# A change to a kernel

A Trainium2 kernel in raw Bass. Each change is traced through the code before it is run; then its result is given, and at the end why.

## The inputs

From the reference program:

~~~python
kernel_name = 'mk_adj_ffn_d1_adj_256_29fe9d'
_drawn_inputs = setup_inputs
def setup_inputs(seed: int = 0):
    np.random.seed(seed)
    _w = jnp.asarray
    def _rec_inputs():
        import jax
        import jax.numpy as jnp
        _gk = jax.random.key(seed)
        x = -0.0005207 + 1.001 * jax.random.normal(jax.random.fold_in(_gk, 1), (8192, 256), jnp.float32)
        _a = jax.random.bernoulli(jax.random.fold_in(_gk, 2), 0.000488281, (8192, 8192))
        adj = _a.astype(jnp.int32)
        return x, adj
    x, adj = _rec_inputs()
    def _L0_gnn_setup():
        import jax, jax.numpy as jnp
        import numpy as np
        ALPHA = 0.2
        MASK_VAL = -9000000000000000.0
        key = jax.random.key(seed)
        k1, k2, k3, k4 = jax.random.split(key, 4)
        N, Fin, Fout = (8192, 256, 256)
        h = jax.random.normal(k1, (N, Fin), dtype=jnp.float32)
        adj = jax.random.randint(k2, (N, N), 0, 2, dtype=jnp.int32)
        W = jax.random.normal(k3, (Fin, Fout), dtype=jnp.float32) * 0.06
        a = jax.random.normal(k4, (2 * Fout, 1), dtype=jnp.float32) * 0.06
        return {'h': h, 'adj': adj, 'W': W, 'a': a}
    _L0_gnn_all = _L0_gnn_setup()
    _L0_gnn_in = {k: v for k, v in _L0_gnn_all.items() if k in ('W', 'a', )}
    del _L0_gnn_all
    def _L0_ffn_setup():
        import jax, jax.numpy as jnp
        import numpy as np
        B, K, D = (512, 16, 256)
        E = 32
        H = int(D * 0.25)
        key = jax.random.key(seed)
        ks = jax.random.split(key, 7)
        d_rs = D ** (-0.5)
        h_rs = H ** (-0.5)
        x = jax.random.normal(ks[0], (B, K, D), dtype=jnp.float32)
        router_w = jax.random.uniform(ks[1], (E, D), jnp.float32, -d_rs, d_rs)
        router_b = jax.random.uniform(ks[2], (E,), jnp.float32, -d_rs, d_rs)
        W1 = jax.random.uniform(ks[3], (E, D, H), jnp.float32, -h_rs, h_rs)
        b1 = jax.random.uniform(ks[4], (E, H), jnp.float32, -h_rs, h_rs)
        W2 = jax.random.uniform(ks[5], (E, H, D), jnp.float32, -d_rs, d_rs)
        b2 = jax.random.uniform(ks[6], (E, D), jnp.float32, -d_rs, d_rs)
        return {'x': x, 'router_w': router_w, 'router_b': router_b, 'W1': W1, 'b1': b1, 'W2': W2, 'b2': b2}
    _L0_ffn_all = _L0_ffn_setup()
    _L0_ffn_in = {k: v for k, v in _L0_ffn_all.items() if k in ('router_w', 'router_b', 'W1', 'b1', 'W2', 'b2', )}
    del _L0_ffn_all
    return {
        "x": x,
        "adj": adj,
        "L0_gnn_W": _L0_gnn_in["W"],
        "L0_gnn_a": _L0_gnn_in["a"],
        "L0_ffn_router_w": _L0_ffn_in["router_w"],
        "L0_ffn_router_b": _L0_ffn_in["router_b"],
        "L0_ffn_W1": _L0_ffn_in["W1"],
        "L0_ffn_b1": _L0_ffn_in["b1"],
        "L0_ffn_W2": _L0_ffn_in["W2"],
        "L0_ffn_b2": _L0_ffn_in["b2"],
    }
def setup_inputs(seed=0):
    import zlib
    import numpy as np
    out = dict(_drawn_inputs(seed))
    spreads = {}
    factors = {'L0_ffn_b1': 6.415}
    for name, (base, spread) in spreads.items():
        noise = np.random.default_rng([zlib.crc32(name.encode()), seed]).standard_normal(out[name].shape)
        drawn = base * np.exp(spread * noise) if base else spread * noise
        out[name] = jnp.asarray(drawn.astype(out[name].dtype))
    for name, factor in factors.items():
        out[name] = (out[name] * factor).astype(out[name].dtype)
    return out
~~~

## The kernel

This version passes the check below. Parts that the changes do not touch are left out, as marked.

~~~python
import concourse.bass as bass
from concourse import mybir
from collections import namedtuple
from contextlib import ExitStack
P = 128
D = 256
DH = D // P
E = 32
H = 64
ROW = 260
Q = 4
TOP = 8
# ... lines 13 to 18 left out
GROUP = 8
# ... lines 20 to 24 left out
def gat_moe(nc, x, adj, gW, ga, rw, rb, W1, b1, W2, b2, out, table, region):
    f32, i32, u32 = mybir.dt.float32, mybir.dt.int32, mybir.dt.uint32
    bf16, f8 = mybir.dt.bfloat16, mybir.dt.float8e4
    ALU, ACT, AX = mybir.AluOpType, mybir.ActivationFunctionType, mybir.AxisListType
    N = x.shape[0]
    NS = N // P
    LAG = NS // GROUP
# ... lines 32 to 34 left out
    SPAN = N + 2 * P
    BLOCKS = NS + E - 1
    NULL_ROW = E // 2 * SPAN
    assert RING % 2 == 0 and 2 * GROUP >= GROUP + GATHERS and BLOCKS // RING <= E and LAG % 2 == 0 and NS % (2 * GROUP) == 0 and NS >= LAG + 4 and 3 * RING <= BLOCKS <= P
    ctx = ExitStack()
    with ctx:
        def sb(name, shape, dt=f32):
            return ctx.enter_context(nc.sbuf_tensor(name, shape, dt))
        def ps(name, shape, dt=f32):
            return ctx.enter_context(nc.psum_tensor(name, shape, dt))
        def sem(name):
            return ctx.enter_context(nc.semaphore(name))
        ident = sb("ident", [P, P])
        ones_f = sb("ones_f", [P, P])
        ones_b = sb("ones_b", [P, P], bf16)
        before = sb("before", [P, P], bf16)
        byte_sign = sb("byte_sign", [P, Q * TOP, KEPT], i32)
        code_base = sb("code_base", [P, Q, TOP, KEPT])
        expert_no = sb("expert_no", [P, E])
# ... lines 54 to 60 stand in the diff
        tail_no = sb("tail_no", [P, KT])
        before_f = sb("before_f", [P, P])
        upto_f = sb("upto_f", [P, P])
        minus_half = sb("minus_half", [P, GROUP])
        part_no = sb("part_no", [P, 1])
        pad_row = sb("pad_row", [P, ROW])
        w_aug = sb("w_aug", [P, DH, D + 2])
        w_raw = sb("w_raw", [P, DH, D])
        w_t = sb("w_t", [P, DH, D])
# ... lines 70 to 89 left out
        raw_all = sb("raw_all", [P, Q * C], i32)
# ... lines 91 to 94 left out
        bits = sb("bits", [P, Q * TOP, KEPT], i32)
# ... lines 96 to 142 left out
        count = sb("count", [P, E])
        c2 = sb("c2", [P, E])
        c3 = sb("c3", [P, E])
        posf = sb("posf", [P, 1])
        posu = [sb(f"posu{i}", [P, 1], u32) for i in range(2)]
        nbi = sb("nbi", [P, E], i32)
        nbj = sb("nbj", [P, E], i32)
        nbf = sb("nbf", [P, E])
        cum = [sb(f"cum{i}", [P, E]) for i in range(2)]
        le = sb("le", [P, E])
# ... lines 153 to 159 stand in the diff
        scores = raw_all[:, :].bitcast(f32)
        adj_block = sb("adj_block", [P, P], i32)
        dsum = sb("dsum", [P, NS])
        dacc = sb("dacc", [P, D])
        flagc = sb("flagc", [P, 2])
        flag_i = sb("flag_i", [1, 2], i32)
        xb = [sb(f"xb{i}", [P, ROW]) for i in range(RING)]
        xnb = [sb(f"xnb{i}", [P, D]) for i in range(2)]
# ... lines 168 to 185 left out
        consts = sem("consts")
# ... lines 187 to 233 left out
        sc_out = [sem(f"sc_out{i}") for i in range(2)]
        v_flag = sem("v_flag")
        pe_flag = sem("pe_flag")
        d_in = sem("d_in")
        d_wh = sem("d_wh")
        d_v = sem("d_v")
        d_pe = sem("d_pe")
        d_a = sem("d_a")
# ... lines 242 to 248 stand in the diff
        a_xb = sem("a_xb")
        v_w2 = sem("v_w2")
        a_w1 = sem("a_w1")
        pe_h = sem("pe_h")
        a_hT = sem("a_hT")
        pe_y = sem("pe_y")
        v_y = sem("v_y")
        y_out = [sem(f"y_out{i}") for i in range(2)]
        VP = 8
        VE = 9
        VD = 8
        VS = 5
        VT = 4
        NONE_WORD = -float(_word_of_signs(0xB8B8B8B8))
        def groups(eng, step):
            def pair(i):
                for par in range(2):
                    step(i * 2 + par, par, i, i * 2 + par > 0, i * 2 + par + 1 < LAG)
            pair(0)
            if LAG > 4:
                with eng.Fori(1, LAG // 2 - 1) as i:
                    for par in range(2):
                        step(i * 2 + par, par, i, True, True)
            if LAG > 2:
                pair(LAG // 2 - 1)
        def does(u):
            return Does(ahead=u + LAG + 1 < NS, search=u + LAG < NS, attend=u < NS, fetch=u + 1 < NS, prepare=u + 2 < NS, load=0 <= u < NS,
                        post=1 <= u < NS + 1, place=2 <= u < NS + 2)
        def rounds(eng, step):
            def peeled(u0, u1):
                for u in range(u0, u1):
                    step(u, u % 2, does(u))
            def loop(u0, u1):
                if u1 > u0:
                    with eng.Fori(u0 // 2, u1 // 2) as i:
                        for par in range(2):
# ... lines 285 to 292 stand in the diff
                for par in range(2):
# ... lines 294 to 301 stand in the diff
        def blocks_loop(eng, stages):
            def step(i, r, turn):
                for stage, lag in stages:
                    if not isinstance(i, int) or 0 <= i - lag < BLOCKS:
                        stage(i - lag, (r - lag) % RING, turn if lag <= r else turn - 1)
            eng.wait_ge(v_plan, PLAN_STEPS)
            eng.nop(nofuse=True)
            steps = eng.value_load(steps_i[0:1, 0:1], min_val=1, max_val=BLOCKS + TAIL)
            for r in range(RING):
                step(r, r, 0)
            with eng.Fori(1, TURNS) as turn:
                with eng.If(steps > turn * RING):
                    for r in range(RING):
                        step(turn * RING + r, r, turn)
            with eng.If(steps > TURNS * RING):
                for i in range(TURNS * RING, BLOCKS + TAIL):
# ... lines 318 to 330 stand in the diff
            def load_group(g, par, i):
                sp.wait_ge(v_xn, g * GROUP + GROUP)
                sp.nop(nofuse=True)
                sp.dma_start(xg[par][:, :, :],
                             x[bass.ds(g * GROUP * P, GROUP * P), :].rearrange("(r p) d -> p r d", p=P)
                             ).then_inc(xg_in[par], 16)
            def load_strip(t):
                for q in range(Q):
                    sp.wait_ge(a_sg, t * Q + q + 1)
                    sp.nop(nofuse=True)
                    sp.dma_start(raw[q], adj[bass.ds(t * P, P), q * C:(q + 1) * C]).then_inc(raw_in[q], 16)
            def load_x(v, par):
                sp.wait_ge(v_post, v * VP + 3)
                sp.nop(nofuse=True)
                sp.dma_start(xr[par][:, :], x[bass.ds(v * P, P), :]).then_inc(xr_in[par], 16)
# ... lines 346 to 349 left out
            load_strip(LAG)
# ... lines 351 to 368 left out
            def step(u, par, do):
                if do.ahead:
                    load_strip(u + LAG + 1)
                if do.load:
                    load_x(u, par)
                if isinstance(u, int) and u >= NS - 2:
# ... lines 375 to 378 left out
            flag = sp.value_load(flag_i[0:1, 0:1], min_val=0, max_val=4 * P)
            with sp.If(flag > 0):
                def dense(t, par):
                    with sp.Fori(0, NS) as b:
                        sp.wait_ge(d_v, t * DV_STRIP + b * DV_A + 1)
                        sp.nop(nofuse=True)
                        sp.dma_start(adj_block[:, :], adj[bass.ds(t * P, P), bass.ds(b * P, P)]).then_inc(d_in, 16)
                        sp.wait_ge(d_in, (t * NS + b) * 16 + 16)
                        sp.nop(nofuse=True)
                    with sp.Fori(0, NS) as b:
                        sp.wait_ge(d_v, t * DV_STRIP + NS * DV_A + 2 + b * 2 + 1)
                        sp.nop(nofuse=True)
                        sp.dma_start(G[0][:, 0, :], table[bass.ds(b * P, P), :]).then_inc(d_wh, 16)
                        sp.wait_ge(d_wh, (t * NS + b) * 16 + 16)
                        sp.nop(nofuse=True)
                    sp.wait_ge(v_post, (t + NS) * VP + 3)
                    sp.nop(nofuse=True)
                    sp.dma_start(xr[par][:, :], x[bass.ds(t * P, P), :]).then_inc(xr_in[par], 16)
                dense_strips(sp, dense)
                sp.wait_ge(sc_out[0], 16 * NS)
# ... lines 399 to 410 stand in the diff
            sp.wait_ge(sc_out[0], 8 * NS)
            sp.nop(nofuse=True)
            sp.wait_ge(sc_out[1], 8 * NS)
            sp.nop(nofuse=True)
            def load_block(b, r, turn):
                row = sp.value_load(plan_i[0:1, bass.ds(b, 1)], min_val=0, max_val=NULL_ROW)
                sp.wait_ge(v_y, b + 1)
                sp.nop(nofuse=True)
                sp.dma_start(xb[r][:, :], region[bass.ds(row, P), :]).then_inc(xb_in[r], 16)
            blocks_loop(sp, [(load_block, 0)])
        @block.gpsimd
        def _(pool):
            pool.memset(ones_f[:, :], 1.0).then_inc(consts, 1)
            pool.memset(ones_b[:, :], 1.0).then_inc(consts, 1)
            pool.memset(ident[:, :], 0.0).then_inc(consts, 1)
            pool.memset(minus_half[:, :], -0.5).then_inc(consts, 1)
            pool.wait_ge(consts, 4)
            pool.nop(nofuse=True)
            pool.affine_select(out=ident[:, :], in_=ident[:, :], compare_op=ALU.not_equal, fill=1.0, base=0,
                               pattern=[[-1, P]], channel_multiplier=1).then_inc(consts, 1)
            pool.affine_select(out=before[:, :], in_=ones_b[:, :], compare_op=ALU.is_gt, fill=0.0, base=0,
                               pattern=[[1, P]], channel_multiplier=-1).then_inc(consts, 1)
            pool.affine_select(out=before_f[:, :], in_=ones_f[:, :], compare_op=ALU.is_gt, fill=0.0, base=0,
                               pattern=[[1, P]], channel_multiplier=-1).then_inc(consts, 1)
            pool.affine_select(out=upto_f[:, :], in_=ones_f[:, :], compare_op=ALU.is_ge, fill=0.0, base=0,
                               pattern=[[1, P]], channel_multiplier=-1).then_inc(consts, 1)
            pool.iota(slot_no[:, :], [[1, P]], base=0, channel_multiplier=0,
                      allow_small_or_imprecise_dtypes=True).then_inc(consts, 1)
            pool.iota(row_code[:, :], [[1, P]], base=1, channel_multiplier=0,
                      allow_small_or_imprecise_dtypes=True).then_inc(consts, 1)
            pool.iota(tail_no[:, :], [[1, KT]], base=0, channel_multiplier=0,
                      allow_small_or_imprecise_dtypes=True).then_inc(consts, 1)
            for par in range(2):
                pool.iota(tail_row[par][:, KT + 2:KT + 3], [[0, 1]], base=1, channel_multiplier=1,
                          allow_small_or_imprecise_dtypes=True).then_inc(consts, 1)
            pool.iota(code_base[:, :, :, :], [[-C, Q], [0, TOP], [-1, KEPT]], base=N, channel_multiplier=0,
# ... lines 447 to 454 stand in the diff
            pool.iota(token_no[:, :], [[P, NS]], base=0, channel_multiplier=1,
                      allow_small_or_imprecise_dtypes=True).then_inc(consts, 1)
            pool.iota(part_no[:, :], [[0, 1]], base=0, channel_multiplier=1,
                      allow_small_or_imprecise_dtypes=True).then_inc(consts, 1)
            pool.wait_ge(v_const, 6)
            pool.nop(nofuse=True)
            for par in range(2):
                pool.dma_start(table[N:N + 1, par * (ROW // 2):(par + 1) * (ROW // 2)],
                               pad_row[0:1, 0:ROW // 2]).then_inc(tab_out[par], 16)
# ... lines 464 to 468 left out
            pool.dma_start(region[NULL_ROW:NULL_ROW + P, :], pad_row[:, :]).then_inc(null_out, 16)
            last_row = pool.to_reg(N - 1)
            mean_row = pool.to_reg(N)
            last_region_row = pool.to_reg(NULL_ROW - 1)
            def group(g, par, i, behind, ahead):
# ... lines 474 to 477 left out
                pool.dma_start(table[bass.ds(g * GROUP * P, GROUP * P), :].rearrange("(r p) d -> p r d", p=P),
# ... lines 479 to 483 left out
            pool.wait_ge(v_s, LAG)
            pool.nop(nofuse=True)
            pool.wait_ge(tab_out[0], 16 + 8 * LAG)
            pool.nop(nofuse=True)
            pool.wait_ge(tab_out[1], 16 + 8 * LAG)
# ... lines 489 to 491 left out
            def gather(par, k0, k1, done):
                for k in range(k0, k1):
                    pool.indirect_dma_start(
                        out=G[par][:, k, :], out_offset=None, in_=table[:, :],
                        in_offset=bass.IndirectOffsetOnAxis(ap=idx[par][:, k:k + 1], axis=0),
                        bounds_check=mean_row if k == 0 else last_row, oob_is_err=False).then_inc(done[par], 16)
# ... lines 498 to 506 left out
            def scatter(w, par):
                pool.wait_ge(v_place, w * VE + VE + VE)
                pool.nop(nofuse=True)
                pool.indirect_dma_start(
                    out=region[:, :], out_offset=bass.IndirectOffsetOnAxis(ap=posu[par][:, 0:1], axis=0),
# ... lines 512 to 526 left out
                    inverse_std(u - 1, 1 - par)
                if do.place:
                    scatter(u - 2, par)
            rounds(pool, step)
            pool.wait_ge(v_flag, 6)
            pool.nop(nofuse=True)
            flag = pool.value_load(flag_i[0:1, 0:1], min_val=0, max_val=4 * P)
            with pool.If(flag > 0):
                def dense(t, par):
# ... lines 536 to 542 stand in the diff
                pool.indirect_dma_start(
                    out=out[:, :], out_offset=bass.IndirectOffsetOnAxis(ap=tok[r % 2][:, 0:1], axis=0),
                    in_=yb[r % 2][:, :], in_offset=None, bounds_check=last_row, oob_is_err=False
                ).then_inc(y_out[r % 2], 16)
            steps = blocks_loop(pool, [(store_block, TAIL)])
            with pool.If(steps > TURNS * RING):
                pool.wait_ge(y_out[0], 16 * ((BLOCKS + 1) // 2))
                pool.nop(nofuse=True)
                pool.wait_ge(y_out[1], 16 * (BLOCKS // 2))
                pool.nop(nofuse=True)
            with pool.If(steps < TURNS * RING + 1):
                for par in range(2):
                    rows_out = pool.value_load(steps_i[0:1, 1 + par:2 + par], min_val=16, max_val=16 * BLOCKS)
# ... lines 556 to 558 left out
        def _(act):
# ... lines 560 to 569 left out
            def transposes(s, r):
# ... lines 571 to 573 left out
                for h in range(DH):
                    act.activation(xT[r % 2][:, h, :], psXn[r % 2][:, h * P:(h + 1) * P], ACT.Copy,
                                   accum_out=xsum[:, h, bass.ds(s, 1)]).then_inc(a_xT, 1)
# ... lines 577 to 601 left out
                act.activation(pr[:, :], ee[:, :], ACT.Exp, bias=nmx[:, 0:1], accum_out=den[:, 0:1]).then_inc(a_p, 1)
            def count_tail(u, par):
                act.wait_ge(pe_slot, u + 1)
                act.wait_ge(v_dec, u * VD + VD)
                act.activation(tail_sign[par][:, :], keys[:, bass.ds(u, 1), KD:K].rearrange("p o k -> p (o k)"), ACT.Sign,
                               accum_out=tails[:, bass.ds(u, 1)]).then_inc(a_tail, 1)
                act.activation(tail_row[par][:, 0:KT], keys[:, bass.ds(u, 1), KD:K].rearrange("p o k -> p (o k)"),
                               ACT.Copy).then_inc(a_tail, 1)
            for q in range(Q):
# ... lines 611 to 616 stand in the diff
                if do.post:
                    attention_sum(u - 1, 1 - par)
                if do.ahead:
                    signs(u + LAG + 1, 1 - par, 0)
                if do.attend:
                    softmax_exp(u)
                if do.post:
                    elu_exp(u - 1)
                if do.ahead:
                    signs(u + LAG + 1, 1 - par, 1)
                    signs(u + LAG + 1, 1 - par, 2)
                if do.post:
# ... lines 629 to 634 stand in the diff
            with act.If(flag > 0):
                def dense(t, par):
                    with act.Fori(0, NS) as b:
                        act.wait_ge(d_v, t * DV_STRIP + NS * DV_A + 2 + b * 2 + 1)
                        act.activation(diag[:, 1, :], scores[:, bass.ds(b * P, P)], ACT.Exp, bias=nmx[:, 0:1],
                                       accum_out=dsum[:, bass.ds(b, 1)]).then_inc(d_a, 1)
                    act.wait_ge(d_v, (t + 1) * DV_STRIP + 1)
                    act.wait_ge(v_post, (t + NS) * VP + 2 * VP)
                    act.activation(hh[:, :], dacc[:, :], ACT.Copy, scale=rden[0][:, 0:1]).then_inc(a_h, 1)
# ... lines 644 to 650 stand in the diff
                               ACT.Copy).then_inc(a_xb, 1)
            def copy_w1(b, r, turn):
                e = act.value_load(plan_i[0:1, bass.ds(b + P, 1)], min_val=0, max_val=E - 1)
                if not isinstance(b, int) or b >= 2:
                    act.wait_ge(a_hT, b - 1)
                act.activation(b1_b[r % 2][:, :], b1_t[:, bass.ds(e, 1)], ACT.Copy)
                act.activation(w1_b[r % 2][:, :, 0:H],
                               w1_sb[:, bass.ds(e, 1), :, :].rearrange("p o h n -> p (o h) n"), ACT.Copy).then_inc(a_w1, 1)
# ... lines 659 to 663 left out
            act.wait_ge(v_plan, PLAN_STEPS)
            blocks_loop(act, [(copy_xT, 1), (hidden, 2), (copy_w1, 0)])
        @block.vector
        def _(v):
# ... lines 668 to 675 left out
            v.memset(most_words[:, :], NONE_WORD).then_inc(v_const, 1)
            v.memset(pad_row[:, 0:D + 2], 0.0)
            v.memset(pad_row[:, D + 2:ROW], NO_TOKEN)
            v.memset(pen[:, :], 0.0)
            v.memset(mean_sb[:, :], 0.0)
            for par in range(2):
                v.memset(x1[par][:, :], 0.0)
                v.memset(hT[par][:, :], 1.0)
# ... lines 684 to 690 stand in the diff
                v.tensor_copy(w_t[:, h, :], psT[:, 0:D]).then_inc(v_w, 1)
            for h in range(DH):
                v.tensor_copy(w_aug[:, h, 0:D], w_raw[:, h, :]).then_inc(v_w, 1)
            for h in range(DH):
                v.wait_ge(pe_w, DH + 1)
                v.tensor_copy(w_aug[:, h, D:D + 2], psL[:, 2 * h:2 * h + 2]).then_inc(v_w, 1)
            v.wait_ge(pe_w, DH + 2)
            v.tensor_copy(rw_t[:, :, :], psC[:, 0:DH * E].rearrange("p (h e) -> p h e", h=DH)).then_inc(v_w, 1)
# ... lines 699 to 708 left out
            def decode_words(t):
                v.wait_ge(v_find, t * Q + Q + 2 * Q)
                v.tensor_tensor(bits[:, :, :],
                                top_word[:, :, :].rearrange("p q n -> p (q n)").bitcast(i32).unsqueeze(2).to_broadcast([P, Q * TOP, KEPT]),
                                byte_sign[:, :, :], ALU.bitwise_and).then_inc(v_dec, 1)
                v.scalar_tensor_tensor(out=code[:, :].rearrange("p (n r) -> p n r", r=KEPT),
                                       in0=top_pos[:, :, :].rearrange("p q n -> p (q n)").unsqueeze(2).to_broadcast([P, Q * TOP, KEPT]),
                                       scalar=-float(KEPT),
                                       in1=code_base[:, :, :, :].rearrange("p q n r -> p (q n) r"),
                                       op0=ALU.mult, op1=ALU.add).then_inc(v_dec, 1)
                v.tensor_tensor(most_words[:, :], most_words[:, :], top_word[:, :, TOP - 1], ALU.max).then_inc(v_dec, 1)
            def decode_keys(t):
                at = t * VD
                v.wait_ge(v_dec, at + 3)
                v.scalar_tensor_tensor(out=key[:, :], in0=bits[:, :, :].rearrange("p n r -> p (n r)"), scalar=0.0,
                                       in1=code[:, :], op0=ALU.is_equal, op1=ALU.mult).then_inc(v_dec, 1)
            def decode_first(t):
                at = t * VD
                v.wait_ge(v_dec, at + 4)
                v.nop(nofuse=True)
                v.max(key16[:, 0:TOP], key[:, :]).then_inc(v_dec, 1)
            def decode_rest(t):
                at = t * VD
                v.wait_ge(v_dec, at + 5)
                v.nop(nofuse=True)
                v.match_replace(key2[:, :], key16[:, 0:TOP], key[:, :], 0.0).then_inc(v_dec, 1)
            def decode_second(t):
                at = t * VD
                v.wait_ge(v_dec, at + 6)
                v.nop(nofuse=True)
                v.max(key16[:, TOP:K], key2[:, :]).then_inc(v_dec, 1)
            def decode_keep(t):
                at = t * VD
                v.wait_ge(v_dec, at + 7)
                v.tensor_copy(keys[:, bass.ds(t, 1), :], key16[:, :].unsqueeze(1)).then_inc(v_dec, 1)
# ... lines 744 to 748 left out
            def group_variances(g):
# ... lines 750 to 754 left out
                v.tensor_scalar(ve[:, :], mv[:, :, 1], EPS, None, ALU.add).then_inc(v_var, 1)
            def normalise(g, par, r):
# ... lines 757 to 760 left out
                v.tensor_scalar(xn[r % 2][:, :], xg[par][:, r, :], mv[:, r, 0:1], rs[:, r:r + 1],
                                ALU.subtract, ALU.mult).then_inc(v_xn, 1)
# ... lines 763 to 767 left out
            def prepare(g, par, i, behind, ahead):
# ... lines 769 to 798 left out
                v.tensor_copy(s2[:, bass.ds(g * GROUP, GROUP)], table_rows_sb[par][:, :, D])
                v.tensor_copy(s1[:, bass.ds(g * GROUP, GROUP)], table_rows_sb[par][:, :, D + 1]).then_inc(v_s, 1)
# ... lines 801 to 805 left out
            decode_words(LAG - 1)
            decode_keys(LAG - 1)
            v.wait_ge(a_xT, 2 * NS + 4)
            v.tensor_reduce(xmean[:, :], xsum[:, :, :], AX.X, ALU.add).then_inc(v_w, 1)
            v.wait_ge(v_w, 3 * DH + 2)
            v.tensor_scalar(xmean[:, :], xmean[:, :], 1.0 / N, None, ALU.mult).then_inc(v_w, 1)
            decode_first(LAG - 1)
            decode_rest(LAG - 1)
            decode_second(LAG - 1)
            v.wait_ge(pe_w, DH + 3)
            v.tensor_copy(mean_sb[:, 0:D + 1], psW[0][0:1, 0:D + 1]).then_inc(v_wh, 1)
            v.wait_ge(v_s, LAG)
            decode_keep(LAG - 1)
            def indices(u, par):
                v.wait_ge(v_dec, u * VD + VD)
                v.tensor_scalar(idx[par][:, 0:KD], keys[:, bass.ds(u, 1), 0:KD].rearrange("p o k -> p (o k)"), -1.0, float(N),
                                ALU.mult, ALU.add).then_inc(v_idx, 1)
            def slots_of_rows(u, par):
# ... lines 824 to 828 left out
                if not isinstance(u, int) or u >= 2:
                    v.wait_ge(pe_slot_p, u - 1)
                v.scalar_tensor_tensor(out=to_slot[par][:, :], in0=slot_no[:, :], scalar=tail_row[par][:, KT + 1:KT + 2],
                                       in1=begun[:, :], op0=ALU.is_lt, op1=ALU.mult).then_inc(v_to_slot, 1)
            def rows_of_slots(u, par):
                at = u * VT
                v.wait_ge(pe_slot, u + 3)
                v.tensor_copy(slot_row[par][:, :], psW[0][:, 0:KT + 3]).then_inc(v_slot, 1)
                v.wait_ge(v_slot, at + 1)
                v.scalar_tensor_tensor(out=slot_col[par][:, :], in0=tail_no[:, :], scalar=slot_row[par][:, KT:KT + 1],
                                       in1=part_no[:, 0:1].to_broadcast([P, KT]), op0=ALU.add, op1=ALU.is_equal).then_inc(v_slot, 1)
                v.tensor_scalar(to_row[par][:, :], row_code[:, :], slot_row[par][:, KT + 2:KT + 3], None,
                                ALU.is_equal).then_inc(v_slot, 1)
                v.wait_ge(v_slot, at + 2)
                v.tensor_tensor_reduce(out=slot_pick[:, :], in0=slot_row[par][:, 0:KT], in1=slot_col[par][:, :], scale=1.0,
                                       scalar=0.0, op0=ALU.mult, op1=ALU.add, accum_out=slot_key[:, :]).then_inc(v_slot, 1)
                v.wait_ge(v_slot, at + 4)
                v.tensor_scalar(idx[par][:, KD:KD + 1], slot_key[:, :], -1.0, float(N), ALU.mult, ALU.add).then_inc(v_tail_idx, 1)
            def slot_scores(u, par, i16):
                v.wait_ge(gat[par], i16)
                v.wait_ge(pe_row_s, u)
                v.tensor_scalar(slot_s[:, :], slot_col[par][:, :], G[par][:, KD, D:D + 1], None, ALU.mult).then_inc(v_slot_s, 1)
            def penalties(u):
                v.tensor_scalar(pen[:, 1:K], keys[:, bass.ds(u, 1), 1:K].rearrange("p o k -> p (o k)"), 0.0,
                                MASK_VAL / ALPHA, ALU.is_equal, ALU.mult).then_inc(v_sm, 1)
            def softmax(u, par):
                at = u * VS
                v.wait_ge(v_sm, at + 1)
                v.scalar_tensor_tensor(out=sc[:, 0:KD], in0=G[par][:, 0:KD, D], scalar=s1[:, bass.ds(u, 1)], in1=pen[:, 0:KD],
                                       op0=ALU.add, op1=ALU.add).then_inc(v_sm, 1)
                v.wait_ge(pe_row_s, u + 1)
                v.scalar_tensor_tensor(out=sc[:, KD:K], in0=psW[1][:, 0:KT], scalar=s1[:, bass.ds(u, 1)], in1=pen[:, KD:K],
                                       op0=ALU.add, op1=ALU.add).then_inc(v_sm, 1)
                v.wait_ge(v_sm, at + 3)
                v.scalar_tensor_tensor(out=ee[:, :], in0=sc[:, :], scalar=ALPHA, in1=sc[:, :],
                                       op0=ALU.mult, op1=ALU.max).then_inc(v_sm, 1)
                v.wait_ge(v_sm, at + 4)
                v.tensor_reduce(nmx[:, :], ee[:, :], AX.X, ALU.max, negate=True).then_inc(v_sm, 1)
            def row_weights(u, par):
# ... lines 868 to 871 left out
                v.tensor_tensor(diag[:, 0:KD, :], ident[:, :].unsqueeze(1).to_broadcast([P, KD, P]),
                                pr[:, 0:KD].unsqueeze(2).to_broadcast([P, KD, P]), ALU.mult).then_inc(v_diag, 1)
            def slot_weights(u, par):
                v.wait_ge(pe_slot_p, u + 1)
                v.tensor_tensor_reduce(out=slot_pick[:, :], in0=psW[1][:, 0:KT], in1=slot_col[par][:, :], scale=1.0,
                                       scalar=0.0, op0=ALU.mult, op1=ALU.add, accum_out=slot_p[:, :]).then_inc(v_diag, 1)
                v.wait_ge(v_diag, 3 * u + 2)
                v.tensor_scalar(diag[:, KD, :], to_row[par][:, :], slot_p[:, 0:1], None, ALU.mult).then_inc(v_diag, 1)
# ... lines 880 to 882 left out
            def post_elu(w):
                v.wait_ge(a_ex, w + 1)
                v.scalar_tensor_tensor(out=el[:, :], in0=ex[:, :], scalar=-1.0, in1=hh[:, :],
                                       op0=ALU.add, op1=ALU.max).then_inc(v_post, 1)
            def post_x1(w, par, i16, stored=None):
# ... lines 888 to 891 left out
                v.tensor_tensor(x1[par][:, 0:D], el[:, :], xr[par][:, :], ALU.add).then_inc(v_post, 1)
# ... lines 893 to 899 left out
            def post_variance(w, par, strip):
                v.wait_ge(v_post, w * VP + 2 * VP + 5)
                v.tensor_scalar(ve2[:, :], x1[par][:, D + 1:D + 2], EPS, None, ALU.add).then_inc(v_post, 1)
                v.tensor_copy(x1[par][:, D + 2:D + 3], token_no[:, bass.ds(strip, 1)]).then_inc(v_post, 1)
            def post_norm(w, par):
                v.wait_ge(pl_rs2, w + 1)
                v.tensor_scalar(xn2[:, :], x1[par][:, 0:D], x1[par][:, D:D + 1], x1[par][:, D + 1:D + 2],
                                ALU.subtract, ALU.mult).then_inc(v_post, 1)
# ... lines 908 to 921 left out
            def place_one_hot(w):
                v.wait_ge(v_place, w * VE + VE + 4)
                v.scalar_tensor_tensor(out=oh[:, :], in0=expert_no[:, :], scalar=ef[:, 0:1], in1=direction[:, :],
                                       op0=ALU.is_equal, op1=ALU.mult).then_inc(v_place, 1)
            def place_ranks(w):
                v.wait_ge(pe_cum, w + 1)
                v.tensor_tensor(c2[:, :], psC[:, 0:E], count[:, :], ALU.add).then_inc(v_place, 1)
                v.tensor_tensor(count[:, :], psC[:, E:2 * E], count[:, :], ALU.add).then_inc(v_place, 1)
            def place_pick(w):
                v.wait_ge(v_place, w * VE + VE + 7)
                v.tensor_tensor_reduce(out=c3[:, :], in0=c2[:, :], in1=oh[:, :], scale=1.0, scalar=0.0,
                                       op0=ALU.mult, op1=ALU.add, accum_out=posf[:, :]).then_inc(v_place, 1)
            def place_position(w, par):
                v.wait_ge(v_place, w * VE + VE + 8)
                v.scalar_tensor_tensor(out=posu[par][:, :], in0=posf[:, :], scalar=-1.0, in1=posf[:, :],
                                       op0=ALU.mult, op1=ALU.max).then_inc(v_place, 1)
# ... lines 938 to 961 left out
            def step(u, par, do):
                t, w, y = u + LAG, u - 1, u - 2
# ... lines 964 to 994 left out
                if do.post:
                    post_x1(w, 1 - par, half_up(w, 1 - par), None if isinstance(w, int) and w < 2 else half_done(w, 1 - par))
# ... lines 997 to 1040 left out
            v.scalar_tensor_tensor(out=flag_i[0:1, 0:1], in0=most_tail[:, :], scalar=float(P), in1=psL[0:1, 0:1],
                                   op0=ALU.is_gt, op1=ALU.add).then_inc(v_flag, 1)
            v.wait_ge(v_flag, 6)
            flag = v.value_load(flag_i[0:1, 0:1], min_val=0, max_val=4 * P)
            with v.If(flag > 0):
                v.wait_ge(v_place, NS * VE + VE)
                v.tensor_copy(count[:, :], region_base[:, :])
                v.engine_nop().then_inc(d_v, 1)
                def dense(t, par):
                    A = t * DV_STRIP + 1
                    with v.Fori(0, NS) as b:
                        at = A + b * DV_A
                        v.tensor_scalar(diag[:, 0, :], ident[:, :], s2[:, bass.ds(b, 1)], None, ALU.mult).then_inc(d_v, 1)
                        v.wait_ge(d_in, (t * NS + b) * 16 + 16)
                        v.tensor_scalar(diag[:, 2, :], adj_block[:, :], 0.0, None, ALU.is_gt).then_inc(d_v, 1)
                        v.wait_ge(d_v, at + 2)
                        v.wait_ge(d_pe, t * 3 * NS + b + 1)
                        v.tensor_scalar(diag[:, 3, :], psC[:, 0:P], s1[:, bass.ds(t, 1)], None, ALU.add).then_inc(d_v, 1)
                        v.tensor_scalar(diag[:, 4, :], diag[:, 2, :], -1.0, -MASK_VAL, ALU.add, ALU.mult).then_inc(d_v, 1)
                        v.wait_ge(d_v, at + 4)
                        v.scalar_tensor_tensor(out=diag[:, 5, :], in0=diag[:, 3, :], scalar=ALPHA, in1=diag[:, 3, :],
                                               op0=ALU.mult, op1=ALU.max).then_inc(d_v, 1)
                        v.wait_ge(d_v, at + 5)
                        v.tensor_tensor(diag[:, 6, :], diag[:, 5, :], diag[:, 2, :], ALU.mult).then_inc(d_v, 1)
                        v.wait_ge(d_v, at + 6)
                        v.tensor_tensor(scores[:, bass.ds(b * P, P)], diag[:, 6, :], diag[:, 4, :], ALU.add).then_inc(d_v, 1)
                        v.wait_ge(d_v, at + 7)
                    at = A + NS * DV_A
                    v.tensor_reduce(mx[:, :], scores[:, :], AX.X, ALU.max).then_inc(d_v, 1)
                    v.wait_ge(d_v, at + 1)
                    v.tensor_scalar(nmx[:, :], mx[:, :], -1.0, None, ALU.mult)
                    v.memset(dacc[:, :], 0.0).then_inc(d_v, 1)
                    with v.Fori(0, NS) as b:
# ... lines 1074 to 1076 left out
                        v.tensor_tensor(dacc[:, :], dacc[:, :], psO[0][:, 0:D], ALU.add).then_inc(d_v, 1)
                    v.wait_ge(d_v, at + 2 + 2 * NS)
                    v.tensor_reduce(den[:, :], dsum[:, :], AX.X, ALU.add)
                    v.drain()
                    v.reciprocal(rden[0][:, :], den[:, :]).then_inc(d_v, 1)
                    post_all(t + NS, par, half_up(t, par) + 8 * NS, t)
                dense_strips(v, dense)
            n = 0
            def planned(ins):
                nonlocal n
# ... lines 1087 to 1098 stand in the diff
            src = 0
            for shift in (1, 2, 4, 8, 16):
                v.wait_ge(v_plan, planned(v.tensor_copy(cum[1 - src][:, 0:shift], cum[src][:, 0:shift])))
                v.wait_ge(v_plan, planned(v.tensor_tensor(cum[1 - src][:, shift:E], cum[src][:, shift:E], cum[src][:, 0:E - shift],
                                        ALU.add)))
                src = 1 - src
            v.wait_ge(v_plan, planned(v.tensor_scalar(le[:, :], cum[src][:, :], part_no[:, 0:1], None, ALU.is_le)))
            v.wait_ge(v_plan, planned(v.tensor_reduce(plan[:, 0:1], le[:, :], AX.X, ALU.add)))
            def pick(col, row, of):
                v.wait_ge(v_plan, planned(v.tensor_tensor_reduce(out=le2[:, :], in0=row[:, :], in1=of[:, :], scale=1.0, scalar=0.0,
                                               op0=ALU.mult, op1=ALU.add, accum_out=plan[:, col:col + 1])))
            pick(1, le, nbf)
            v.wait_ge(v_plan, planned(v.tensor_scalar(plan[:, 2:3], plan[:, 1:2], part_no[:, 0:1], -float(P), ALU.subtract, ALU.mult)))
# ... lines 1112 to 1117 stand in the diff
            v.wait_ge(v_plan, planned(v.tensor_tensor(plan[:, 6:7], plan[:, 2:3], plan[:, 4:5], ALU.add)))
            assert n == PLAN_ROWS
            v.wait_ge(v_plan, planned(v.tensor_scalar(steps_f[:, 0:1], cum[src][0:1, E - 1:E], float(TAIL), None, ALU.add)))
            v.wait_ge(v_plan, planned(v.tensor_scalar(turn_of[:, :], expert_no[0:1, :], float(RING), steps_f[:, 0:1],
                                                      ALU.mult, ALU.is_lt)))
            v.wait_ge(v_plan, planned(v.tensor_reduce(steps_f[:, 1:2], turn_of[:, 0:TURNS], AX.X, ALU.add)))
            v.wait_ge(v_plan, planned(v.tensor_copy(steps_i[:, 0:1], steps_f[:, 0:1])))
            for par in range(2):
                stored = (RING - TAIL + 1 - par) // 2
                v.wait_ge(v_plan, planned(v.tensor_scalar(steps_i[:, 1 + par:2 + par], steps_f[:, 1:2], 16.0 * RING / 2,
                                                          16.0 * (stored - RING // 2), ALU.mult, ALU.add)))
            v.wait_ge(pe_plan, 1)
            v.wait_ge(v_plan, planned(v.tensor_copy(plan_i[:, 0:P], psC[0:1, 0:P])))
            v.wait_ge(v_plan, planned(v.tensor_scalar(plan_i[:, P:2 * P], psC[0:1, P:2 * P], float(E - 1), None, ALU.min)))
            assert n == PLAN_STEPS
            def block_norm(b, r, turn):
                v.wait_ge(xb_in[r], turn * 16 + 16)
                if not isinstance(b, int) or b >= 2:
                    v.wait_ge(pe_xb, b - 1)
                v.tensor_scalar(xnb[r % 2][:, :], xb[r][:, 0:D], xb[r][:, D:D + 1], xb[r][:, D + 1:D + 2],
                                ALU.subtract, ALU.mult).then_inc(v_xb, 1)
            def block_rows(b, r, turn):
                v.wait_ge(pe_y, b + 1)
                if not isinstance(b, int) or b > 1:
                    v.wait_ge(y_out[r % 2], (b - r % 2) * 8)
                v.tensor_copy(tok[r % 2][:, :], xb[r][:, D + 2:D + 3])
                v.scalar_tensor_tensor(out=yb[r % 2][:, :], in0=psO[r % 2][:, 0:D], scalar=0.0, in1=xb[r][:, 0:D],
                                       op0=ALU.max, op1=ALU.add).then_inc(v_y, 1)
            def copy_w2(b, r, turn):
                e = v.value_load(plan_i[0:1, bass.ds(b + P, 1)], min_val=0, max_val=E - 1)
                v.tensor_copy(w2_b[r % 2][0:H + 1, :], w2_sb[:, bass.ds(e, 1), :].rearrange("p o n -> p (o n)")).then_inc(v_w2, 1)
            v.wait_ge(ffn_in, 16 * 8)
            blocks_loop(v, [(copy_w2, 2), (block_norm, 0), (block_rows, 3)])
        @block.tensor
        def _(pe):
            pe.sem_inc(pe_xT, 2)
            pe.sem_inc(pe_wh, 2)
            pe.sem_inc(pe_o, 2)
# ... lines 1156 to 1162 stand in the diff
                    pe.wait_ge(v_w, fh)
                    pe.nop(nofuse=True)
                for kh in range(DH):
                    mm = pe.transpose(psT[:, kh * P:(kh + 1) * P], w_raw[:, kh, fh * P:(fh + 1) * P], ident[:, :])
                mm.then_inc(pe_w, 1)
            pe.wait_ge(v_w, DH)
            pe.nop(nofuse=True)
            for kh in range(DH):
# ... lines 1171 to 1208 left out
            def tail_ends(u):
                pe.wait_ge(a_tail, 2 * u + 1)
                if not isinstance(u, int) or u:
                    pe.wait_ge(v_ends, 2 * u - 1)
                pe.nop(nofuse=True)
                pe.matmul(psP[:, 0:1], before_f[:, :], tails[:, bass.ds(u, 1)], start=True, stop=True)
                pe.matmul(psP[:, 1:2], upto_f[:, :], tails[:, bass.ds(u, 1)], start=True, stop=True).then_inc(pe_ends, 1)
            def tail_slots(u, par):
                pe.wait_ge(v_to_slot, u + 1)
                pe.wait_ge(a_tail, 2 * u + 2)
                if not isinstance(u, int) or u:
# ... lines 1220 to 1223 left out
            def tail_scores(u, par):
                pe.wait_ge(v_slot_s, u + 1)
                if not isinstance(u, int) or u:
# ... lines 1227 to 1285 left out
            flag = pe.value_load(flag_i[0:1, 0:1], min_val=0, max_val=4 * P)
            with pe.If(flag > 0):
                def dense(t, par):
                    with pe.Fori(0, NS) as b:
                        pe.wait_ge(d_v, t * DV_STRIP + 1 + b * DV_A + 1)
                        pe.matmul(psC[:, 0:P], ones_f[:, :], diag[:, 0, :], start=True, stop=True).then_inc(d_pe, 1)
                    with pe.Fori(0, NS) as b:
# ... lines 1293 to 1301 left out
            pe.wait_ge(v_plan, PLAN_ROWS)
            pe.nop(nofuse=True)
            for j, col in ((0, 6), (1, 0)):
                mm = pe.matmul(psC[0:1, j * P:(j + 1) * P], plan[:, col:col + 1], ident[:, :], start=True, stop=True)
# ... lines 1306 to 1317 left out
            def block_output(b, r, turn):
                pe.wait_ge(a_hT, b + 1)
                if isinstance(b, int) and b + 2 >= BLOCKS:
# ... lines 1321 to 1327 left out
def _word_of_signs(bits):
    import numpy as np
    return abs(float(np.array([bits], np.uint32).view(np.float32)[0]))
_INS = ["x", "adj", "L0_gnn_W", "L0_gnn_a", "L0_ffn_router_w", "L0_ffn_router_b",
        "L0_ffn_W1", "L0_ffn_b1", "L0_ffn_W2", "L0_ffn_b2"]
def kernel(**inputs):
# ... lines 1334 to 1342 left out
    N = arrays["in_x"].shape[0]
    args.append(nc.dram_tensor("out_x", (N, D), mybir.dt.float32, kind="ExternalOutput").ap())
# ... lines 1345 to 1347 left out
    return run(nc, [arrays], core_ids=[0]).results[0]["out_x"]
~~~

## The check

Each version is built for the chip and then run in the instruction-level simulator with its race detector on. The run must end, and the outputs must be finite and agree with the reference within bounds. A version can fail by a data race, a semaphore race, a deadlock, NaN or inf, wrong values, a read of memory that it has not written, or a refusal by the build. The simulator fills memory that was never written with NaN and refuses most reads of bytes that still belong to an earlier tile.

## Change 1, to the kernel above

~~~diff
--- before.py
+++ after.py
@@ -54,7 +54,7 @@
         region_base = sb("region_base", [P, E])
         direction = sb("direction", [P, E])
         first_block = sb("first_block", [P, E])
-        pad_shift = sb("pad_shift", [P, E])
+        tokens = sb("tokens", [P, E])
         token_no = sb("token_no", [P, NS])
         slot_no = sb("slot_no", [P, P])
         row_code = sb("row_code", [P, P])
@@ -153,7 +153,6 @@
         le2 = sb("le2", [P, E])
         plan = sb("plan", [P, 8])
         plan_i = sb("plan_i", [1, 2 * P], i32)
-        pad_i = sb("pad_i", [1, E], i32)
         steps_f = sb("steps_f", [1, 2])
         turn_of = sb("turn_of", [1, E])
         steps_i = sb("steps_i", [1, 4], i32)
@@ -242,7 +241,6 @@
         v_plan = sem("v_plan")
         pe_plan = sem("pe_plan")
         pad_out = sem("pad_out")
-        pad_out_pool = sem("pad_out_pool")
         xb_in = [sem(f"xb_in{i}") for i in range(RING)]
         v_xb = sem("v_xb")
         pe_xb = sem("pe_xb")
@@ -285,8 +283,8 @@
                             step(i * 2 + par, par, does(u0))
             peeled(0, 4)
             loop(4, NS - LAG - 2)
-            peeled(max(4, NS - LAG - 2), NS - LAG)
-            loop(NS - LAG, NS - 2)
+            peeled(max(4, NS - LAG - 2), NS - LAG + 2)
+            loop(NS - LAG + 2, NS - 2)
             peeled(NS - 2, NS + 2)
         def dense_strips(eng, step):
             with eng.Fori(0, NS // 2) as i:
@@ -294,8 +292,7 @@
                     step(i * 2 + par, par)
         DV_A = 7
         DV_STRIP = NS * DV_A + 2 + NS * 2 + 1
-        PLAN_PADS = 2
-        PLAN_ROWS = PLAN_PADS + 27
+        PLAN_ROWS = 29
         PLAN_STEPS = PLAN_ROWS + 8
         TURNS = BLOCKS // RING
         TAIL = 3
@@ -318,13 +315,6 @@
                     step(i, i % RING, i // RING)
             return steps
         block = ctx.enter_context(nc.Block())
-        def pad_experts(eng, first, end, done):
-            eng.wait_ge(v_plan, PLAN_PADS)
-            eng.nop(nofuse=True)
-            with eng.Fori(first // 2, end // 2) as pair:
-                rows = [eng.value_load(pad_i[0:1, bass.ds(pair * 2 + k, 1)], min_val=0, max_val=NULL_ROW) for k in range(2)]
-                for row in rows:
-                    eng.dma_start(region[bass.ds(row, P), :], pad_row[:, :]).then_inc(done, 16)
         @block.sync
         def _(sp):
             sp.dma_start(w_raw[:, :, :], gW.rearrange("(h p) n -> p h n", p=P)).then_inc(const_in, 16)
@@ -399,12 +389,9 @@
                 sp.nop(nofuse=True)
                 sp.wait_ge(sc_out[1], 16 * NS)
                 sp.nop(nofuse=True)
-            pad_experts(sp, 0, 10, pad_out)
             sp.wait_ge(v_plan, PLAN_STEPS)
             sp.nop(nofuse=True)
-            sp.wait_ge(pad_out, 16 * 20)
-            sp.nop(nofuse=True)
-            sp.wait_ge(pad_out_pool, 16 * (E - 20))
+            sp.wait_ge(pad_out, 16 * E)
             sp.nop(nofuse=True)
             sp.wait_ge(null_out, 16)
             sp.nop(nofuse=True)
@@ -447,8 +434,8 @@
                       allow_small_or_imprecise_dtypes=True).then_inc(consts, 1)
             pool.iota(expert_no[:, :], [[1, E]], base=0, channel_multiplier=0,
                       allow_small_or_imprecise_dtypes=True).then_inc(consts, 1)
-            for tile, at, step_odd in ((region_base, 0, SPAN - 1), (direction, 1, -2),
-                                       (first_block, 0, SPAN - P), (pad_shift, 0, 1 - P)):
+            for tile, at, step_odd in ((region_base, P, SPAN - 2 * P - 1), (direction, 1, -2),
+                                       (first_block, P, SPAN - 3 * P)):
                 by_pair = SPAN if tile in (region_base, first_block) else 0
                 pool.iota(tile[:, :], [[by_pair, E // 2], [step_odd, 2]], base=at, channel_multiplier=0,
                           allow_small_or_imprecise_dtypes=True).then_inc(consts, 1)
@@ -536,7 +523,6 @@
                     inverse_std(t + NS, par)
                     scatter(t + NS, par)
                 dense_strips(pool, dense)
-            pad_experts(pool, 20, E, pad_out_pool)
             def store_block(b, r, turn):
                 pool.wait_ge(v_y, b + 1 + RING)
                 pool.nop(nofuse=True)
@@ -611,6 +597,10 @@
                 signs(LAG, 0, q)
             for u in range(2):
                 count_tail(u, u)
+            def pads(u):
+                for e in range((u - NS + LAG) * E // 2, (u - NS + LAG + 1) * E // 2):
+                    at = e // 2 * SPAN + e % 2 * (SPAN - P)
+                    act.dma_start(region[at:at + P, :], pad_row[:, :]).then_inc(pad_out, 16)
             def step(u, par, do):
                 if do.prepare:
                     count_tail(u + 2, par)
@@ -629,6 +619,8 @@
                     transposes2(u - 1)
                 if do.ahead:
                     signs(u + LAG + 1, 1 - par, 3)
+                if isinstance(u, int) and NS - LAG <= u < NS - LAG + 2:
+                    pads(u)
             rounds(act, step)
             act.wait_ge(v_flag, 6)
             flag = act.value_load(flag_i[0:1, 0:1], min_val=0, max_val=4 * P)
@@ -644,7 +636,6 @@
                     elu_exp(t + NS)
                     transposes2(t + NS)
                 dense_strips(act, dense)
-            pad_experts(act, 10, 20, pad_out)
             def copy_xT(b, r, turn):
                 act.wait_ge(pe_xb, b + 1)
                 act.activation(xTb[r % 2][:, :, :].rearrange("p h n -> p (h n)"), psX[r % 2][:, 0:D],
@@ -684,7 +675,7 @@
                 v.memset(w1_b[par][:, :, :], 0.0)
                 v.memset(w2_b[par][:, :], 0.0)
             v.memset(slot_s[:, :], 0.0).then_inc(v_const, 1)
-            v.wait_ge(consts, 21)
+            v.wait_ge(consts, 20)
             v.tensor_copy(count[:, :], region_base[:, :]).then_inc(v_const, 1)
             for h in range(DH):
                 v.wait_ge(pe_w, h + 1)
@@ -1087,12 +1078,9 @@
                 n += 1
                 ins.then_inc(v_plan, 1)
                 return n
-            v.wait_ge(v_plan, planned(v.tensor_tensor(cum[0][:, :], count[:, :], pad_shift[:, :], ALU.add)))
-            v.wait_ge(v_plan, planned(v.tensor_copy(pad_i[:, :], cum[0][0:1, :])))
-            assert n == PLAN_PADS
             v.wait_ge(v_plan, planned(v.tensor_tensor(nbf[:, :], count[:, :], region_base[:, :], ALU.subtract)))
-            v.wait_ge(v_plan, planned(v.tensor_tensor(nbf[:, :], nbf[:, :], direction[:, :], ALU.mult)))
-            v.wait_ge(v_plan, planned(v.tensor_scalar(nbi[:, :], nbf[:, :], float(P - 1), None, ALU.add)))
+            v.wait_ge(v_plan, planned(v.tensor_tensor(tokens[:, :], nbf[:, :], direction[:, :], ALU.mult)))
+            v.wait_ge(v_plan, planned(v.tensor_scalar(nbi[:, :], tokens[:, :], float(P - 1), None, ALU.add)))
             v.wait_ge(v_plan, planned(v.tensor_scalar(nbj[:, :], nbi[:, :], 7, None, ALU.arith_shift_right)))
             v.wait_ge(v_plan, planned(v.tensor_copy(nbf[:, :], nbj[:, :])))
             v.wait_ge(v_plan, planned(v.tensor_copy(cum[0][:, :], nbj[:, :])))
@@ -1112,6 +1100,9 @@
             v.wait_ge(v_plan, planned(v.tensor_scalar(le[:, :], expert_no[:, :], plan[:, 0:1], None, ALU.is_equal)))
             pick(3, le, direction)
             pick(4, le, first_block)
+            pick(7, le, tokens)
+            v.wait_ge(v_plan, planned(v.scalar_tensor_tensor(out=plan[:, 2:3], in0=plan[:, 7:8], scalar=-float(P), in1=plan[:, 2:3],
+                                                             op0=ALU.add, op1=ALU.min)))
             v.wait_ge(v_plan, planned(v.tensor_scalar(plan[:, 5:6], plan[:, 0:1], float(E), float(NULL_ROW), ALU.is_ge, ALU.mult)))
             v.wait_ge(v_plan, planned(v.tensor_tensor(plan[:, 2:3], plan[:, 2:3], plan[:, 3:4], ALU.mult)))
             v.wait_ge(v_plan, planned(v.tensor_tensor(plan[:, 4:5], plan[:, 4:5], plan[:, 5:6], ALU.add)))
@@ -1156,7 +1147,7 @@
             pe.sem_inc(pe_lg, 1)
             pe.sem_inc(pe_slot, 2)
             pe.wait_ge(const_in, 16 * 5)
-            pe.wait_ge(consts, 21)
+            pe.wait_ge(consts, 20)
             pe.nop(nofuse=True)
             for fh in range(DH):
                 if fh:
~~~

### Trace

1. The diff, hunk by hunk:
- `pad_shift` [P,E] becomes `tokens` [P,E]; `pad_i` and the semaphore `pad_out_pool` go.
- `rounds` peels up to `NS - LAG + 2`, and its second loop starts there.
- `PLAN_PADS` goes and `PLAN_ROWS = 29`.
- `pad_experts` goes, with its calls on sync, pool and scalar.
- sync waits `pad_out` for `16 * E`.
- The bases of `region_base` and `first_block` move; one iota goes.
- scalar gains `pads(u)`: 32 DMAs from `pad_row` into `region`.
- vector and tensor wait `consts` for 20.
- The plan loses two steps and gains `pick(7, le, tokens)` and a min into `plan[:, 2:3]`.

2. Names. `tokens` is written by `planned(v.tensor_tensor(tokens, nbf, direction, ALU.mult))`, waited at once, and next read by the `nbi` line and `pick(7, ...)`. `nbf` is overwritten afterwards by `tensor_copy(nbf, nbj)`, but `tokens` is its own buffer. Column 7 exists, since `plan` is [P, 8]. No printed line still names `pad_shift`, `pad_i` or `pad_out_pool`. Space shrinks.

3. `consts` count. Four memsets and four affine selects make 8. `slot_no`, `row_code`, `tail_no` make 11, two `tail_row` 13, `code_base` 14, `expert_no` 15. The loop now gives 3, making 18; `token_no` and `part_no` give 20. Both printed waits ask for 20, which is the total, so they are met and cover `region_base`.

4. Rounds. NS = 64, LAG = 8. `peeled(0,4)`, `loop(4,54)`, `peeled(54,58)`, `loop(58,62)`, `peeled(62,66)`. Does one `does(58)` hold for 58 to 61? `ahead` (u+9<64) and `search` (u+8<64) are false throughout; `attend`, `fetch`, `prepare` (61+2 = 63 < 64) and `load` are true throughout; `post` and `place` are true. It holds, and 58 is even, so parity is kept. Every engine shares this function, so the sequences agree.

5. Pads. At u = 56, e runs over `range(0, 16)`; at u = 57, over `range(16, 32)`. Both are integers in the peeled part, so 32 DMAs of 16 give 512 = `16 * E`. An expert e even writes rows e/2·8448 to +127; odd writes +8320 to +8447. The sync wait takes the full total, the only value at which the Trainium skill's DMA page says all data has landed.

6. Does anything order the read of `pad_row` after its memsets? Vector writes it before `v.memset(slot_s...)` increments `v_const`, at the start of its stream. By u = 56 scalar has met `act.wait_ge(v_dec, u * VD + VD)` in `count_tail` many times, and those increments come from later vector instructions. Those waits sit on activations, not on a nop before the DMA. The printed order puts 56 rounds of such waits ahead, far more than a queue of 8 holds, so the read is ordered behind the memsets.

7. Do pads collide with scatters still in flight? Scatter positions start at `region_base`. Even: P + pair·SPAN going up. Odd: P + SPAN − 2P − 1 = SPAN − P − 1 = 8319, going down. Between 128 and 8319 lie 8192 rows = N, so a pair's tokens cannot meet each other or reach rows 0–127 or 8320–8447. Disjoint bytes, and `NULL_ROW` is a third range.

8. Block start, by numbers. `plan[:, 2:3]` is first (block − blocks before)·128. The new line gives min(tokens − 128, that).
- Even, 300 tokens: offsets 0, 128, min(172, 256) = 172. Starts 128, 256, 300; the last covers rows 300–427, ending at the last token, 128+299.
- Odd, 300: `first_block` = 128 + 8448 − 384 = 8192; starts 8192, 8064, 8020. Lowest token 8319 − 299 = 8020. Correct.
- Even, 50 tokens: offset −78, start 50, rows 50–177: pads 50–127, tokens 128–177. Odd, 50: 8192 + 78 = 8270, rows 8270–8397: tokens 8270–8319, pads above.
- Empty block: `le` is all zero, `plan[:,7]` = 0, offset −128, times direction 0 gives 0; the start is `NULL_ROW`.
Every row read is a written token or pad row, and nothing reaches the partner expert.

9. The min line's operands: in0 [P,1], in1 [P,1], immediate −128, output equal to in1 in place. All are SBUF f32 on vector, starting at partition 0. It runs before `plan[:,2:3]` is multiplied by `plan[:,3:4]`, and each `planned` step is waited. Rows removed 2, added 1 + 1, so `n == PLAN_ROWS` stays 29 (old 2 + 27); the 8 later steps stand.

10. Overlap: the third block above re-reads rows 300–383, which the second also held. Those tokens' `out` rows are stored twice. Values: each row passes through the same normalisation and the same expert weights, and rows do not mix, so both stores carry equal numbers. Are the stores ordered? `yb[r % 2]` alternates and `block_rows` waits `y_out[r % 2]` only for the store two blocks back, so adjacent stores may be in flight together. The Trainium skill says nothing orders DMAs by queue alone; with equal bytes either is right. Whether the detector compares the row lists of two scatters issued from one queue does not follow from the code. What can be said is that the old pads, gated on `v_plan`, ran beside the last scatters to `region[:, :]` and passed, so a scatter is not charged with the whole tensor. This stays an open possibility for a data race.

11. The removed block carried waits on `v_plan`; sync keeps `v_plan >= PLAN_STEPS` and `null_out` before `load_block`, and both `sc_out` waits remain. `region` reads therefore follow tokens, pads and the null row. The dense branch resets `count` from the moved `region_base`, consistently.

12. Weighing: counts, addresses and semaphores agree. The riskiest new access is the twice-stored `out` row from neighbouring blocks; it is closed for values by equal data, and for order only by both stores going out on the pool queue. The pad DMA's source is closed by the `v_dec` waits. The expectation is a pass, with a data race on `out` as the main alternative.

Verdict before the run: it passes the check (chance of passing: 66 in 100).

### Result

The version failed with a data race.

~~~text
RaceCondition: Single-core race (core 0)
WRITE(out_x) without proper synchronization with prior op WRITE(out_x) that updates y_out0 to 16, but this WRITE only waited on y_out0 >= 0. Both are SDMA packets (numbered per (queue, engine) ring, over the whole run, in the order their producers registered them): prior is packet #460 on SWDGE queue 0 (qPoolDynamic) engine 13; current is packet #461 on SWDGE queue 0 (qPoolDynamic) engine 0: different SDMA engines of one queue, and nothing but a waited semaphore orders packets across engines. Remedy: wait the earlier DMA's semaphore before issuing the later one, or keep every packet of one des [cut]
Prior Instruction I-1581 :  PL DMACopy out=[dt.float32@out_x_set:[[256, 8192], [1, 256]]] in=[dt.float32@yb0_set:[[256, 128], [1, 256]], dt.uint32@tok0_set:[[1, 128], [1, 1]], R[Pool_val_8191_1109]] queue=qPoolDynamic mode=Copy oob_is_err=False cce_op=AluOpType.bypass single_packet=False ant_dge_precooked=False  update:S[y_out0]+=16
Current Instruction I-1584 :  PL DMACopy out=[dt.float32@out_x_set:[[256, 8192], [1, 256]]] in=[dt.float32@yb1_set:[[256, 128], [1, 256]], dt.uint32@tok1_set:[[1, 128], [1, 1]], R[Pool_val_8191_1109]] queue=qPoolDynamic mode=Copy oob_is_err=False cce_op=AluOpType.bypass single_packet=False ant_dge_precooked=False  update:S[y_out1]+=16
~~~

## Trying a fix

Step 10 left this open. I-1581 stores block 0 (`y_out0` to 16, engine 13); I-1584 stores block 1 (engine 0), having waited `y_out0 >= 0`. The new `op1=ALU.min` overlaps neighbours only, so each store needs its predecessor's full count. The remedy text is cut.

~~~diff
--- before.py
+++ after.py
@@ -525,4 +525,7 @@
                 dense_strips(pool, dense)
             def store_block(b, r, turn):
+                if not isinstance(b, int) or b >= 1:
+                    pool.wait_ge(y_out[1 - r % 2], (b + r % 2) * 8)
+                    pool.nop(nofuse=True)
                 pool.wait_ge(v_y, b + 1 + RING)
                 pool.nop(nofuse=True)
~~~

Block 1 now waits `y_out[1]`'s partner, `y_out[0]`, for 16; block 2 waits `y_out[1]` for 16; block 3 waits `y_out[0]` for 32. Each value is all that earlier stores add, so no wait is unreachable, and the next increment on that semaphore follows the wait in pool's order. Vector still needs only the store two blocks back. The remaining risk is a fault later in the run, in values or in the closing waits, that the race hid. Chance of passing: 88 in 100.

The patched version passed the check.

The run confirms that ordering adjacent stores removes the race and that the new waits are met; it was not run on a chip. The patch cures the fault but over-orders: "each store needs its predecessor's full count" is false, since only an expert's last two blocks can share rows. It gives up the overlap of all adjacent stores. Making the repeated `tok` entries `NO_TOKEN` in `block_rows` would be another place to mend, which was not tried.

## Why change 1 failed

The deciding rule, as the message puts it, is that nothing but a waited semaphore orders packets across engines. The message states it, and the Trainium skill's DMA page agrees.

Before the change every block started a whole multiple of 128 rows from its expert's first, so no two blocks held the same token and adjacent stores needed no order.

On a chip both stores should carry equal values, since each row meets the same weights, so likely only the checker objects (not run).

The trace in hindsight. Step 10 reached the right pair of stores and found them unordered: "so adjacent stores may be in flight together". It then left the matter as "an open possibility", and step 12 called it closed "for order only by both stores going out on the pool queue". That contradicts the rule step 10 itself cites, that the queue alone does not order the two stores. Equal bytes were allowed to soften the forecast, although the check lists a data race as a failure whatever the values.

The printed code was enough: before the patched version, `store_block` waits only `v_y`, and step 8's own starts overlap in 84 rows. Step 10's inference that a scatter is not charged with the whole tensor gave no cover, because these stores share real rows. The counts in steps 3, 4, 5, 7 and 9 hold on recounting.

To carry over. When a change lets two blocks cover the same rows, check that their stores to the shared output rows are joined by a waited semaphore; equal data and a shared DMA queue do not order them.
